# Setup reordering (image buffers, weight loads, QKV split) and the norm step handed over in half-chunks, in a raw Bass attention-plus-recurrence kernel

A Trainium2 kernel in raw Bass, reviewed for correctness before it was run.

## The reference

~~~python
import numpy as np
import jax
import jax.numpy as jnp
def _softmax(x, axis=-1):
    return jax.nn.softmax(x, axis=axis)
def _gelu(x):
    return jax.nn.gelu(x, approximate=True)
def _silu(x):
    return jax.nn.silu(x)
def _sigmoid(x):
    return jax.nn.sigmoid(x)
def _layernorm(x, axis=-1, eps=1e-05):
    m = jnp.mean(x, axis=axis, keepdims=True)
    v = jnp.var(x, axis=axis, keepdims=True)
    return (x - m) / jnp.sqrt(v + eps)
def _scatter_add(tgt, idx, src, axis=0):
    return tgt.at[idx].add(src)
def _segment_sum(src, seg, n):
    return jax.ops.segment_sum(src, seg, n)
kernel_name = 'mk_cond_resid_d2_seqx_r2_710a6b'
def setup_inputs(seed: int=0):
    np.random.seed(seed)
    _w = jnp.asarray
    def _rec_inputs():
        import jax
        import jax.numpy as jnp
        _rk = jax.random.key(seed)
        x = -0.0002919 + 1 * jax.random.normal(jax.random.fold_in(_rk, 1), (8, 512, 512), jnp.float32)
        _lenS = 512 - jax.random.randint(jax.random.fold_in(_rk, 7), (8,), 0, max(1, 512 // 4) + 1, jnp.int32)
        _lenS2 = 512 - jax.random.randint(jax.random.fold_in(_rk, 8), (8,), 0, max(1, 512 // 4) + 1, jnp.int32)
        cond_1024 = 0.0061147 + 1.02565 * jax.random.normal(jax.random.fold_in(_rk, 11), (8, 512), jnp.float32)
        _validS = jnp.arange(512)[None, :] < _lenS[:, None]
        _validS2 = jnp.arange(512)[None, :] < _lenS2[:, None]
        _causal = jnp.tril(jnp.ones((512, 512), dtype=bool))
        mask_Bx1x1xS_ff0 = jnp.where(jnp.ones((8, 1, 1, 512), dtype=bool), 0.0, -1000000000.0).astype(jnp.float32)
        return (x, cond_1024, mask_Bx1x1xS_ff0)
    x, cond_1024, mask_Bx1x1xS_ff0 = _rec_inputs()
    def _L0_cond_setup():
        import jax, jax.numpy as jnp
        import numpy as np
        EMBED = 512
        HEADS = 16
        HDIM = EMBED // HEADS
        MASK_OUT = -10000.0
        def _split_heads(t):
            B, T, _ = t.shape
            return t.reshape(B, T, HEADS, HDIM).transpose(0, 2, 1, 3)
        key = jax.random.key(seed)
        ks = jax.random.split(key, 12)
        B, S = (4, 1023)
        scale = 0.02
        return {'word_hidden_states': jax.random.normal(ks[0], (B, S, EMBED), jnp.float32), 'image_hidden_states': jax.random.normal(ks[1], (B, EMBED), jnp.float32), 'attention_mask': jnp.zeros((B, 1, 1, S), jnp.float32), 'c_attn_w': jax.random.normal(ks[2], (EMBED, 3 * EMBED), jnp.float32) * scale, 'c_attn_b': jnp.zeros((3 * EMBED,), jnp.float32), 'c_proj_w': jax.random.normal(ks[3], (EMBED, EMBED), jnp.float32) * scale, 'c_proj_b': jnp.zeros((EMBED,), jnp.float32), 'uk_w': jax.random.normal(ks[4], (EMBED, EMBED), jnp.float32) * scale, 'uk_b': jnp.zeros((EMBED,), jnp.float32), 'uv_w': jax.random.normal(ks[5], (EMBED, EMBED), jnp.float32) * scale, 'uv_b': jnp.zeros((EMBED,), jnp.float32)}
    _L0_cond_all = _L0_cond_setup()
    _L0_cond_in = {k: v for k, v in _L0_cond_all.items() if k in ('c_attn_w', 'c_attn_b', 'c_proj_w', 'c_proj_b', 'uk_w', 'uk_b', 'uv_w', 'uv_b')}
    del _L0_cond_all
    def _L1_cond_setup():
        import jax, jax.numpy as jnp
        import numpy as np
        N, T, D, H = (64, 256, 512, 512)
        key = jax.random.key(seed)
        k1, k2, k3, k4 = jax.random.split(key, 4)
        x = jax.random.normal(k1, (N, T, D), dtype=jnp.float32)
        h0 = jax.random.normal(k2, (N, H), dtype=jnp.float32)
        Wx = jax.random.normal(k3, (D, H), dtype=jnp.float32) / np.sqrt(D)
        Wh = jax.random.normal(k4, (H, H), dtype=jnp.float32) / np.sqrt(H)
        b = jnp.zeros((H,), dtype=jnp.float32)
        return {'x': x, 'h0': h0, 'Wx': Wx, 'Wh': Wh, 'b': b}
    _L1_cond_all = _L1_cond_setup()
    _L1_cond_in = {k: v for k, v in _L1_cond_all.items() if k in ('Wx', 'Wh', 'b')}
    del _L1_cond_all
    return {'x': x, 'cond_1024': cond_1024, 'mask_Bx1x1xS_ff0': mask_Bx1x1xS_ff0, 'L0_cond_c_attn_w': _L0_cond_in['c_attn_w'], 'L0_cond_c_attn_b': _L0_cond_in['c_attn_b'], 'L0_cond_c_proj_w': _L0_cond_in['c_proj_w'], 'L0_cond_c_proj_b': _L0_cond_in['c_proj_b'], 'L0_cond_uk_w': _L0_cond_in['uk_w'], 'L0_cond_uk_b': _L0_cond_in['uk_b'], 'L0_cond_uv_w': _L0_cond_in['uv_w'], 'L0_cond_uv_b': _L0_cond_in['uv_b'], 'L1_cond_Wx': _L1_cond_in['Wx'], 'L1_cond_Wh': _L1_cond_in['Wh'], 'L1_cond_b': _L1_cond_in['b']}
def reference(x, cond_1024, mask_Bx1x1xS_ff0, L0_cond_c_attn_w, L0_cond_c_attn_b, L0_cond_c_proj_w, L0_cond_c_proj_b, L0_cond_uk_w, L0_cond_uk_b, L0_cond_uv_w, L0_cond_uv_b, L1_cond_Wx, L1_cond_Wh, L1_cond_b):
    import jax
    import jax.numpy as jnp
    def _L0_cond_ref(word_hidden_states, image_hidden_states, attention_mask, c_attn_w, c_attn_b, c_proj_w, c_proj_b, uk_w, uk_b, uv_w, uv_b):
        import jax, jax.numpy as jnp
        import numpy as np
        EMBED = 512
        HEADS = 16
        HDIM = EMBED // HEADS
        MASK_OUT = -10000.0
        def _split_heads(t):
            B, T, _ = t.shape
            return t.reshape(B, T, HEADS, HDIM).transpose(0, 2, 1, 3)
        B, S, _ = word_hidden_states.shape
        qkv = word_hidden_states @ c_attn_w + c_attn_b
        q_word, k_word, v_word = jnp.split(qkv, 3, axis=-1)
        img = image_hidden_states[:, None, :]
        k_img = img @ uk_w.T + uk_b
        v_img = img @ uv_w.T + uv_b
        k = jnp.concatenate([k_img, k_word], axis=1)
        v = jnp.concatenate([v_img, v_word], axis=1)
        q = _split_heads(q_word)
        k = _split_heads(k)
        v = _split_heads(v)
        scores = jnp.einsum('bhqd,bhkd->bhqk', q, k) / jnp.sqrt(jnp.float32(HDIM))
        qi = jnp.arange(S)[:, None]
        kj = jnp.arange(S + 1)[None, :]
        causal = kj <= qi + 1
        scores = jnp.where(causal[None, None], scores, jnp.float32(MASK_OUT))
        zero_col = jnp.zeros(attention_mask.shape[:-1] + (1,), attention_mask.dtype)
        mask = jnp.concatenate([zero_col, attention_mask], axis=-1)
        scores = scores + mask
        attn = jax.nn.softmax(scores, axis=-1)
        out = jnp.einsum('bhqk,bhkd->bhqd', attn, v)
        out = out.transpose(0, 2, 1, 3).reshape(B, S, EMBED)
        out = out @ c_proj_w + c_proj_b
        return out
    def _L1_cond_ref(x, h0, Wx, Wh, b):
        import jax, jax.numpy as jnp
        import numpy as np
        N, T, D, H = (64, 256, 512, 512)
        xw = jnp.einsum('ntd,dh->nth', x, Wx) + b
        def step(prev_h, xw_t):
            next_h = jnp.tanh(prev_h @ Wh + xw_t)
            return (next_h, next_h)
        _, hs = jax.lax.scan(step, h0, jnp.swapaxes(xw, 0, 1))
        return jnp.swapaxes(hs, 0, 1)
    x = x + _L0_cond_ref(x, cond_1024, mask_Bx1x1xS_ff0, L0_cond_c_attn_w, L0_cond_c_attn_b, L0_cond_c_proj_w, L0_cond_c_proj_b, L0_cond_uk_w, L0_cond_uk_b, L0_cond_uv_w, L0_cond_uv_b)
    x = x + _L1_cond_ref(x, cond_1024, L1_cond_Wx, L1_cond_Wh, L1_cond_b)
    return x
_drawn_inputs = setup_inputs
def setup_inputs(seed=0):
    import zlib
    import numpy as np
    out = dict(_drawn_inputs(seed))
    spreads = {'L0_cond_c_attn_b': (0.0, 0.1),
     'L0_cond_c_proj_b': (0.0, 0.1),
     'L0_cond_uk_b': (0.0, 2.0),
     'L0_cond_uv_b': (0.0, 0.8),
     'L1_cond_b': (0.0, 0.1)}
    factors = {'L0_cond_uk_w': 8.0, 'L0_cond_uv_w': 7.353}
    for name, (base, spread) in spreads.items():
        noise = np.random.default_rng([zlib.crc32(name.encode()), seed]).standard_normal(out[name].shape)
        drawn = base * np.exp(spread * noise) if base else spread * noise
        out[name] = jnp.asarray(drawn.astype(out[name].dtype))
    for name, factor in factors.items():
        out[name] = (out[name] * factor).astype(out[name].dtype)
    return out
~~~

## The kernel before

This version passed the check below.

Parts that the change does not touch are left out, as marked.

~~~python
from contextlib import ExitStack
import concourse.bass as bass
from concourse import mybir
P = 128
Q = 32
B = 8
S = 512
D = 512
H = 16
DH = D // H
C = D // P
HC = H // C
BLOCKS = S // P
PAIRS = B // 2
UNITS = 2 * H
STEPS = S // (BLOCKS * PAIRS)
HALF = STEPS // 2
SCALE = DH ** -0.5
ROOT = DH ** 0.5
BANK = 512
KEYLAG = [4, 2, 2, 2]
PVLAG = [6, 4, 4, 4]
HELD_COLUMNS = 4 * S
HELD = [HELD_COLUMNS // (P * (p + 1)) for p in range(BLOCKS)]
TILES = [2 * (P + S) // (P * (p + 2)) for p in range(BLOCKS)]
F32 = mybir.dt.float32
F32R = mybir.dt.float32r
ALU = mybir.AluOpType
ACT = mybir.ActivationFunctionType
LEAD = 16
V_STORES = 32 * PAIRS * (BLOCKS - 1)
KQ_STORES = 16 * 6
WEIGHT_LOADS = 16 * 2
SETUP_LOADS = 16 * 11
WAITS = {("xt", 1), ("head", 1), ("norm", 1)}
# ... lines 36 to 79 left out
SIDE_JOBS = {"imgturn": "pimgt", "rowturn": "rbc"}
JOBS = ("xt", "q", "k", "v", "imgscore", "proj", "wx", "x1n", "out")
# ... lines 82 to 90 left out
def attention_recurrence(nc, x, cond, mask, w_qkv, b_qk, b_v, w_proj, b_proj, uk_w, uk_b, uv_w, uv_b,
                         w_x, w_h, b_h, ident_in, causal_in, headmask_in, out):
    JOB = [jobs(p) for p in range(BLOCKS + 1)]
# ... lines 94 to 96 left out
    with ExitStack() as ctx:
        def sb(name, shape, dt=F32):
            return ctx.enter_context(nc.sbuf_tensor(name, shape, dt))
        def sem(name):
            return ctx.enter_context(nc.semaphore(name))
# ... lines 102 to 145 left out
        dense = [ctx.enter_context(nc.psum_tensor(f"dense{i}", [P, BANK], F32)) for i in range(2)]
        scores = [ctx.enter_context(nc.psum_tensor(f"scores{i}", [P, BANK], F32)) for i in range(2)]
        turned = [ctx.enter_context(nc.psum_tensor(f"turned{i}", [P, BANK], F32)) for i in range(2)]
        pv = ctx.enter_context(nc.psum_tensor("pv", [P, BANK], F32))
        rec = ctx.enter_context(nc.psum_tensor("rec", [P, BANK], F32))
        kT_hi, kT_lo = attnT_hi, attnT_lo
        rinvx = x1nat[:, 0, :].rearrange("p (h q) -> p h q", h=H)
        rbc = x1nat[:, 1, :].rearrange("p (c q) -> p c q", c=C)
        headmask = qT[:, 0:2, :].rearrange("p a n -> p (a n)")
        cond_sb = osb[0:B, :]
        image_w = [wx, wh]
        xw_flat = xw[:].rearrange("p a b c e t -> p (a b c e t)")
        probs_flat = probs_held
        W2 = 3 * D // 2
        raw_qkv = [xw_flat[:, W2 * i:W2 * (i + 1)] for i in range(5)]
        raw_qkv += [probs_flat[:, 0:W2], x1T[:].rearrange("p f t -> p (f t)")[:, 0:W2],
                    msk[:].rearrange("p e n -> p (e n)")[:, 0:W2]]
        raw_proj = [vst[:, c // 2, 2 + c % 2, :] for c in range(C)]
        imgTx = rbc.rearrange("p f (b h) -> p f b h", b=B)
        pre_all = pre[:].rearrange("p f q -> p (f q)")
        x1kept = xw[:].rearrange("p a b f e t -> p a b (f e t)").rearrange(
            "p a b (k f e t) -> p a b k f e t", k=2, f=C, e=2)
        x1step = qT[:].rearrange("p f t -> p (f t)").rearrange("p (k f b t) -> p k f b t", k=2, f=C, b=B)
        kq_dram = nc.dram_tensor("kq_dram", [3, PAIRS, P, C, 2, P + S], F32, kind="Internal").ap()
        v_dram = nc.dram_tensor("v_dram", [B, S, D], F32, kind="Internal").ap()
        vimg_dram = nc.dram_tensor("vimg_dram", [B, H, D], F32, kind="Internal").ap()
        x1_dram = nc.dram_tensor("x1_dram", [B, S, D], F32, kind="Internal").ap()
# ... lines 173 to 242 left out
        def wait_copied(eng, p, r, name, i):
            n = JOB[p][name, i]
            eng.wait_ge(dense_copied[n % 2], since(r * (JOB[p]["count"] // 2) + (base[p] // 2 + n // 2 + 1)))
        def wait_bank(eng, p, r, name, i):
            n = JOB[p][name, i]
            eng.wait_ge(dense_copied[n % 2], since(r * (JOB[p]["count"] // 2) + (base[p] // 2 + n // 2)))
        def bank(p, name, i):
            return dense[JOB[p][name, i] % 2]
        def copied(p, name, i):
            return dense_copied[JOB[p][name, i] % 2]
        def staged_by(p, r):
            return r * 32 + 32 if p == 0 else r * 48 + (PAIRS * 32 + (p - 1) * PAIRS * 48 + 48)
        def step_count(p, r, s):
            return r * STEPS + ((p - 1) * PAIRS * STEPS + s)
        def rec_bank(p, i):
            return scores[0] if p == BLOCKS and i % 2 == 0 else rec
        def split_product(out, hi, lo, moving_hi, moving_lo, first, last):
            pe = nc.tensor
            pe.matmul(out, hi, moving_hi, start=first, stop=False)
            pe.matmul(out, hi, moving_lo, start=False, stop=False)
            return pe.matmul(out, lo, moving_hi, start=False, stop=last)
        def since(n):
            return n + LEAD
        def after_vimg(n):
            return n + 16
        def alone(eng):
            eng.nop(nofuse=True)
        block = ctx.enter_context(nc.Block())
        @block.sync
        def _(sp):
            for tile, a in ((ident[:], ident_in), (cond_sb, cond), (ukb[:], uk_b), (headmask, headmask_in),
                            (bv[:], uv_b.rearrange("(a n) -> a n", a=1).broadcast_to([P, D])),
                            (bqk[:], b_qk), (bproj[:], b_proj), (bx[:], b_h), (causal[:], causal_in),
                            (vst[:, 0, :, :], uk_w), (vst[:, 1, :, :], uv_w)):
                sp.dma_start(tile, a).then_inc(setup_loaded, 16)
            for i in range(2 * C):
                f, half = divmod(i, 2)
                sp.dma_start(raw_qkv[i], w_qkv[:, f, W2 * half:W2 * (half + 1)]).then_inc(qkv_loaded[i], 16)
            sp.wait_ge(setup_turned, 2 * C)
            for c in range(C):
                sp.dma_start(raw_proj[c], w_proj[:, c, :]).then_inc(proj_loaded, 16)
            sp.wait_ge(setup_product, 2)
            for tile, w in ((wx, w_x), (wh, w_h)):
                sp.dma_start(tile[:], w).then_inc(weights_loaded, 16)
            sp.wait_ge(image_ready, 1)
            sp.dma_start(bv[:], b_v.rearrange("(a n) -> a n", a=1).broadcast_to([P, D])).then_inc(bv_loaded, 16)
            for stored in (v_stored, x1_stored, out_stored):
                sp.wait_ge(stored, after_vimg(0))
            sp.wait_ge(low_ready, 2 * C)
            for p in range(BLOCKS):
                with sp.Fori(0, PAIRS) as r:
                    g = trip(p, r)
                    sp.wait_ge(attn_summed, since(g * 2))
                    for e in range(2):
                        sp.dma_start(xin[:, e, :], x[bass.ds(r * 2 + e, 1), P * p:P * p + P, :]).then_inc(x_loaded, 16)
                    sp.wait_ge(v_stored, after_vimg(g * 32) if p < BLOCKS - 1 else after_vimg(V_STORES))
                    for e in range(2):
                        batch = bass.ds(r * 2 + e, 1)
                        sp.dma_start(msk[:, e, 0:P * (p + 1)], mask[batch, 0, 0, 0:P * (p + 1)]
                                     .broadcast_to([P, P * (p + 1)])).then_inc(staged[e], 16)
                        sp.dma_start(vimg[:, e, :], vimg_dram[batch, :, :]).then_inc(staged[e], 16)
                        if p:
                            sp.dma_start(vst[:, e, 0:p, :], v_dram[batch, 0:P * p, :]
                                         .rearrange("a (n q) d -> a q n d", q=P)).then_inc(staged[e], 16)
                    for k in range(2 * C):
                        e, c = divmod(k, C)
                        if k < 2:
                            for name, parts, at in (("q", (qT_hi, qT_hi, qT_lo), 0),
                                                    ("k", (kT_hi, kT_lo, kT_hi), P * (p + 1))):
                                wait_copied(sp, p, r, name, 2 * k)
                                wait_copied(sp, p, r, name, 2 * k + 1)
                                alone(sp)
                                for part, src in enumerate(parts):
# ... lines 316 to 319 left out
                        if k in (0, 2):
                            sp.wait_ge(kq_stored[k // 2], g * KQ_STORES + KQ_STORES)
                            alone(sp)
                        sp.wait_ge(scores_ready, since(g * UNITS + HC * max(0, k - TILES[p] + 1)))
                        alone(sp)
                        for part in range(3):
                            sp.dma_start(heads_tile(p, k)[Q * part:Q * part + Q].bitcast(F32),
                                         kq_dram[part, bass.ds(r, 1), :, c, e, 0:P + P * (p + 1)]
                                         .rearrange("a (j d) t -> d (a j) t", d=Q)).then_inc(tile_loaded[k % TILES[p]], 16)
        @block.gpsimd
        def _(pool):
            for lead in [*dense_copied, *turned_copied, shifted_ready, turned_ready, pv_done, attn_summed,
                         attn_ready, scores_ready]:
                pool.sem_inc(lead, LEAD)
            pool.wait_ge(image_ready, 2)
            for rows, stored in ((slice(0, 3 * Q // 2), v_stored), (slice(3 * Q // 2, 3 * Q), x1_stored),
                                 (slice(3 * Q, P), out_stored)):
                pool.dma_start(vimg_dram.rearrange("b h d -> (b h) d")[rows, :], xin[rows, 0, :]).then_inc(stored, 16)
            pool.wait_ge(setup_loaded, SETUP_LOADS)
            def load_x1(p, r, k):
                pool.dma_start(x1out[:], x1_dram[:, bass.ds(r * STEPS + ((p - 1) * P + k * HALF), HALF), :]
                               ).then_inc(x1out_loaded, 16)
            for p in range(BLOCKS + 1):
                if p:
                    pool.wait_ge(x1_stored, after_vimg(p * PAIRS * 32))
                with pool.Fori(0, PAIRS) as r:
                    g = trip(p, r)
                    for kind, i in order(p):
                        if kind == "xt" and i == 0:
                            for e in range(2):
                                pool.wait_ge(staged[e], staged_by(p, r))
                                alone(pool)
                                pool.tensor_scalar(msk[:, e, 0:P * (p + 1)], msk[:, e, 0:P * (p + 1)], ROOT, None,
                                                   ALU.mult).then_inc(mask_scaled, 1)
                                pool.wait_ge(mask_scaled, g * 2 + (e + 1))
                                pool.tensor_tensor(msk[:, e, P * p:P * (p + 1)], msk[:, e, P * p:P * (p + 1)],
                                                   causal[:], ALU.add).then_inc(mask_ready, 1)
                        elif kind == "k" and i == C // 2:
                            wait_copied(pool, p, r, "q", C - 2)
                            wait_copied(pool, p, r, "q", C - 1)
                            alone(pool)
                            pool.tensor_tensor(qT[:], qT_hi[:].bitcast(F32), qT_lo[:].bitcast(F32), ALU.add).then_inc(q_whole, 1)
                        elif kind == "head" and i == 2 and p < BLOCKS - 1:
                            for e in range(2):
                                wait_copied(pool, p, r, "v", 2 + e)
                            alone(pool)
                            for e in range(2):
                                pool.dma_start(v_dram[bass.ds(r * 2 + e, 1), P * p:P * p + P, :],
                                               vst[:, e, p, :]).then_inc(v_stored, 16)
                        elif kind == "x1n":
                            wait_copied(pool, p, r, "x1n", i)
                            alone(pool)
                            pool.dma_start(x1_dram[bass.ds(r * 2 + i, 1), P * p:P * p + P, :],
                                           x1nat[:, i, :]).then_inc(x1_stored, 16)
                        elif kind == "step" and i == 0:
                            load_x1(p, r, 0)
                        elif kind == "out":
                            wait_copied(pool, p, r, "out", i)
                            alone(pool)
                            pool.dma_start(out[:, bass.ds(r * STEPS + ((p - 1) * P + i * HALF), HALF), :], osb[:]
                                           ).then_inc(out_stored, 16)
                            if i == 0:
                                load_x1(p, r, 1)
            pool.wait_ge(out_stored, after_vimg(16 * 2 * PAIRS * BLOCKS))
            pool.wait_ge(v_stored, after_vimg(V_STORES))
            pool.wait_ge(x1_stored, after_vimg(32 * PAIRS * BLOCKS))
        @block.scalar
        def _(act):
            for i in range(2 * C):
                f, half = divmod(i, 2)
                act.wait_ge(qkv_loaded[i], 16)
                act.copy(wqkv_hi[:, f, W2 * half:W2 * (half + 1)], raw_qkv[i]).then_inc(high_ready, 1)
            act.wait_ge(setup_loaded, SETUP_LOADS)
            act.wait_ge(proj_loaded, 16 * C)
            for c in range(C):
                act.copy(wproj_hi[:, c, :], raw_proj[c]).then_inc(high_ready, 1)
            for p in range(BLOCKS + 1):
                n = P * (p + 1)
                def head(r, u):
                    g = trip(p, r)
                    v = u - KEYLAG[p]
                    if 0 <= v < UNITS and v % 2:
                        act.wait_ge(turned_ready, since(g * UNITS + (v + 1)))
                        act.wait_ge(pv_done, since(g * UNITS + (v - 1)))
                        act.copy(probsT[:, 1, 0:n], turned[1][:, 0:n]).then_inc(turned_copied[1], 1)
                    if u < UNITS:
                        e, h = divmod(u, H)
                        act.wait_ge(shifted_ready, since(g * UNITS + (u + 1)))
                        act.activation(held(p)[:, u % HELD[p], :], held(p)[:, u % HELD[p], :], ACT.Exp, scale=-1.0,
                                       bias=nmax[:, e, h:h + 1], accum_out=rowsum[:, e, h:h + 1]).then_inc(probs_ready, 1)
                with act.Fori(0, PAIRS) as r:
                    g = trip(p, r)
                    for kind, i in order(p):
# ... lines 413 to 429 left out
                        elif kind == "imgturn":
                            wait_dense(act, p, r, "pimgt", i)
                            act.copy(pimgT[:], bank(p, "pimgt", i)[0:H, 0:P]).then_inc(copied(p, "pimgt", i), 1)
                        elif kind == "rowturn":
                            wait_dense(act, p, r, "rbc", i)
                            act.copy(x1nat[:, 1, :], bank(p, "rbc", i)[:, :]
                                     ).then_inc(copied(p, "rbc", i), 1)
                        elif kind == "norm":
                            for stored in kq_stored:
                                act.wait_ge(stored, g * KQ_STORES + KQ_STORES)
                            act.wait_ge(attn_ready, since(g * 2 + (i + 1)))
                            act.copy(attnT_hi[:, :, P * i:P * i + P], x1T[:, :, P * i:P * i + P]).then_inc(attn_high, 1)
                        elif kind == "wx":
                            wait_dense(act, p, r, "wx", i)
                            cells = xw[:, bass.ds(r, 1), :, i] if p % 2 == 0 else xw[:, :, bass.ds(r, 1), i]
                            act.activation(cells.rearrange("p a g e t -> p (a g) e t"),
                                           bank(p, kind, i)[:, 0:2 * P].rearrange("p (e g t) -> p g e t", e=2, g=PAIRS),
                                           ACT.Identity, bias=bx[:, i:i + 1]).then_inc(copied(p, kind, i), 1)
                        elif kind == "keep":
                            wait_copied(act, p, r, "proj", i)
                            alone(act)
# ... lines 451 to 453 left out
                        elif kind == "x1n":
                            wait_dense(act, p, r, "x1n", i)
                            act.copy(folded(x1nat[:, i, :]),
                                     bank(p, kind, i)[:, :].rearrange("p (f j c) -> p f j c", f=C, j=C)
                                     ).then_inc(copied(p, kind, i), 1)
                        elif kind == "step":
                            act.wait_ge(pre_ready, step_count(p, r, i) + 1)
                            act.activation(hist[:, i // HALF, :, :, i % HALF], pre[:, :, 0:B], ACT.Tanh).then_inc(h_ready, 1)
        @block.vector
        def _(dve):
            dve.memset(rec[:], 0.0).then_inc(zeroed, 1)
            dve.memset(kimg[:], 0.0).then_inc(zeroed, 1)
            dve.wait_ge(zeroed, 2)
            for e, banks in ((0, scores + turned), (1, dense + [pv, scores[1]])):
                for f in range(C):
                    dve.wait_ge(setup_turned, e * C + f + 1)
                    dve.tensor_copy(image_w[e][:, f, :], banks[f][:, :]).then_inc(setup_copied, 1)
            dve.wait_ge(setup_turned, 2 * C + 1)
            dve.tensor_copy(imgT[:], scores[0][:, 0:C * B].rearrange("p (f b) -> p f b", f=C)).then_inc(setup_copied, 1)
            dve.tensor_copy(hist[:, 1, :, :, HALF - 1],
                            scores[0][:, 0:C * B].rearrange("p (f b) -> p f b", f=C)).then_inc(h_ready, 1)
            dve.wait_ge(setup_copied, 2 * C + 1)
            dve.tensor_copy(imgTx, imgT[:].unsqueeze(3).broadcast_to([P, C, B, H])).then_inc(setup_copied, 1)
            dve.wait_ge(setup_product, 1)
            for j in range(HC):
                rows = slice(Q * j, Q * j + Q)
                dve.tensor_tensor(kimg[rows, :, :, j], scores[1][rows, 0:C * B].rearrange("p (c b) -> p c b", c=C),
                                  ukb[rows, :].unsqueeze(2).broadcast_to([Q, C, B]), ALU.add).then_inc(kimg_ready, 1)
            dve.wait_ge(setup_product, 2)
            dve.tensor_tensor(xin[:, 1, :], turned[0][:, :], bv[:], ALU.add).then_inc(image_ready, 1)
            dve.wait_ge(image_ready, 1)
            dve.tensor_tensor(xin[:, 0, :], xin[:, 1, :], headmask, ALU.mult).then_inc(image_ready, 1)
            for i in range(2 * C):
                f, half = divmod(i, 2)
                part = slice(W2 * half, W2 * (half + 1))
                dve.wait_ge(high_ready, i + 1)
                dve.tensor_tensor(wqkv_lo[:, f, part], raw_qkv[i], wqkv_hi[:, f, part].bitcast(F32), ALU.subtract
                                  ).then_inc(low_ready, 1)
            for c in range(C):
                dve.wait_ge(high_ready, 2 * C + c + 1)
                dve.tensor_tensor(wproj_lo[:, c, :], raw_proj[c], wproj_hi[:, c, :].bitcast(F32), ALU.subtract
                                  ).then_inc(low_ready, 1)
            for p in range(BLOCKS + 1):
                n = P * (p + 1)
                if p == BLOCKS:
                    dve.wait_ge(x1_kept, C * PAIRS)
                elif p:
                    for i in range(2):
                        dve.wait_ge(dense_copied[i], since(base[p] // 2))
                def head(r, u):
                    g = trip(p, r)
                    if u < UNITS:
                        e, h = divmod(u, H)
                        dve.wait_ge(scores_ready, since(g * UNITS + (u + 1)))
                        dve.wait_ge(turned_ready, since(g * UNITS + (u - HELD[p] + 1)))
                        if h == 0:
                            dve.wait_ge(mask_ready, g * 2 + (e + 1))
# ... lines 511 to 516 left out
                    if 0 <= v < UNITS and v % 2 == 0:
                        dve.wait_ge(turned_ready, since(g * UNITS + (v + 1)))
                        dve.wait_ge(pv_done, since(g * UNITS + (v - 1)))
                        dve.tensor_copy(probsT[:, 0, 0:n], turned[0][:, 0:n]).then_inc(turned_copied[0], 1)
                def set_out(r, half):
                    alone(dve)
                    dve.tensor_copy(x1step[:, half].rearrange("p f b t -> p f (b t)")
                                    .rearrange("p f (g u) -> p g f u", g=PAIRS),
                                    x1kept[:, bass.ds(r, 1), :, half].rearrange("p a g f e t -> p (a g) f (e t)")
                                    ).then_inc(x1_set_out[half], 1)
                with dve.Fori(0, PAIRS) as r:
                    g = trip(p, r)
                    for kind, i in order(p):
# ... lines 530 to 535 left out
                        if kind in ("q", "k"):
# ... lines 537 to 539 left out
                            dve.scalar_tensor_tensor(out=lo[:, i, :], in0=bank(p, kind, i)[:, 0:2 * P],
                                                     scalar=bqk[:, t, i:i + 1], in1=hi[:, i, :].bitcast(F32),
                                                     op0=ALU.add, op1=ALU.subtract).then_inc(copied(p, kind, i), 1)
                        elif kind == "v":
                            wait_dense(dve, p, r, "v", i)
                            if i == 0:
                                dve.wait_ge(v_stored, after_vimg(g * 32) if p < BLOCKS - 1 else after_vimg(V_STORES))
                                dve.wait_ge(bv_loaded, 16)
                            e, half = divmod(i, 2)
                            cols = slice(half * D // 2, (half + 1) * D // 2)
# ... lines 550 to 558 left out
                        elif kind == "imgprob":
                            dve.wait_ge(shifted_ready, since(g * UNITS + (i + 1) * H))
                            dve.tensor_tensor(dimg[:, i, :], nmax[:, i, :], nimg[:, i, :], ALU.subtract
                                              ).then_inc(dimg_ready, 1)
                        elif kind == "imgturn":
# ... lines 564 to 567 left out
                            dve.wait_ge(total_ready, g * 2 + (i + 1))
                            dve.reciprocal(rinv[:, i, :], total[:, i, :]).then_inc(recip_ready, 1)
                            dve.wait_ge(recip_ready, g * 2 + (i + 1))
                            dve.wait_ge(x1_stored, after_vimg(g * 32))
                            dve.tensor_copy(rinvx, rinv[:, i, :].unsqueeze(2).broadcast_to([P, H, Q])
                                            ).then_inc(rinv_ready, 1)
                        elif kind == "norm":
                            dve.wait_ge(attn_summed, since(g * 2 + (i + 1)))
                            wait_copied(dve, p, r, "rbc", i)
                            mine = slice(P * i, P * i + P)
                            dve.tensor_tensor(x1T[:, :, mine], pv[:, :].rearrange("p (c q) -> p c q", c=C),
                                              rbc, ALU.mult).then_inc(attn_ready, 1)
                            dve.wait_ge(attn_high, g * 2 + (i + 1))
                            dve.tensor_tensor(attnT_lo[:, :, mine], x1T[:, :, mine], attnT_hi[:, :, mine].bitcast(F32),
                                              ALU.subtract).then_inc(attn_split, 1)
                        elif kind == "proj":
                            wait_dense(dve, p, r, "proj", i)
                            dve.scalar_tensor_tensor(out=x1T[:, i, :], in0=bank(p, kind, i)[:, 0:2 * P],
                                                     scalar=bproj[:, i:i + 1], in1=xT_hi[:, i, :].bitcast(F32),
                                                     op0=ALU.add, op1=ALU.add).then_inc(x1_begun, 1)
                            dve.wait_ge(x1_begun, g * C + (i + 1))
                            dve.tensor_tensor(x1T[:, i, :], x1T[:, i, :], xT_lo[:, i, :].bitcast(F32), ALU.add
                                              ).then_inc(copied(p, kind, i), 1)
                        elif kind == "step":
# ... lines 592 to 597 left out
                            if p == BLOCKS:
                                dve.tensor_tensor(pre[:, :, 0:B], pre[:, :, 0:B],
                                                  bx[:].unsqueeze(2).broadcast_to([P, C, B]), ALU.add).then_inc(pre_ready, 1)
                                if i == 0:
                                    set_out(r, 1)
                            else:
                                cells = xw[:, :, bass.ds(r, 1), :, :, i] if p % 2 else xw[:, bass.ds(r, 1), :, :, :, i]
                                sums = pre[:, :, 0:B].rearrange("p f (b e) -> p f b e", e=2)
                                dve.tensor_tensor(sums, sums, cells.rearrange("p a g f e -> p f (a g) e"),
                                                  ALU.add).then_inc(pre_ready, 1)
                        elif kind == "out":
                            o = r * 2 + ((p - 1) * PAIRS * 2 + i)
                            wait_dense(dve, p, r, "out", i)
                            dve.wait_ge(x1out_loaded, o * 16 + 16)
                            dve.wait_ge(out_stored, after_vimg(o * 16))
                            dve.tensor_tensor(folded(osb[:]),
                                              bank(p, kind, i)[:, :].rearrange("p (f j c) -> p f j c", f=C, j=C),
                                              folded(x1out[:]), ALU.add).then_inc(copied(p, kind, i), 1)
        @block.tensor
        def _(pe):
# ... lines 618 to 630 left out
            for c in range(C):
                for f in range(C):
                    last = pe.matmul(scores[1][:, B * c:B * c + B], image_w[0][:, f, P * c:P * c + P], imgT[:, f, :],
                                     start=f == 0, stop=f == C - 1)
            last.then_inc(setup_product, 1)
            pe.wait_ge(setup_copied, 2 * C + 2)
            for f in range(C):
                last = pe.matmul(turned[0][:, :], rbc[:, f, :], image_w[1][:, f, :],
                                 start=f == 0, stop=f == C - 1)
            last.then_inc(setup_product, 1)
            pe.wait_ge(image_ready, 2)
            pe.wait_ge(kimg_ready, HC)
            pe.wait_ge(h_ready, 1)
            pe.wait_ge(zeroed, 2)
            pe.wait_ge(low_ready, 2 * C)
            for p in range(BLOCKS + 1):
                n = P * (p + 1)
                def head(r, u):
                    g = trip(p, r)
                    if u < UNITS:
                        e, h = divmod(u, H)
                        c, j = divmod(h, HC)
                        if h == 0:
                            pe.wait_ge(staged[e], staged_by(p, r))
                        k = C * e + c
                        if j == 0:
                            pe.wait_ge(tile_loaded[k % TILES[p]], tile_loads(p, r, k))
                        pe.wait_ge(shifted_ready, since(g * UNITS + (u - 1)))
                        pe.matmul(scores[u % 2][:, 0:n], heads_tile(p, k)[0:3 * Q, j, 0:P],
                                  heads_tile(p, k)[0:3 * Q, j, P:P + n], start=True, stop=True
                                  ).then_inc(scores_ready, 1)
                    if KEYLAG[p] <= u < UNITS + KEYLAG[p]:
                        v = u - KEYLAG[p]
                        pe.wait_ge(probs_ready, g * UNITS + (v + 1))
                        pe.wait_ge(turned_copied[v % 2], since(g * H + (v // 2)))
                        for k in range(p + 1):
                            last = pe.transpose(turned[v % 2][:, P * k:P * k + P], held(p)[:, v % HELD[p], P * k:P * k + P], ident[:])
                        last.then_inc(turned_ready, 1)
                    if u >= PVLAG[p]:
                        v = u - PVLAG[p]
                        e, h = divmod(v, H)
                        c, j = divmod(h, HC)
                        pe.wait_ge(turned_copied[v % 2], since(g * H + (v // 2 + 1)))
                        if h == 0:
                            pe.wait_ge(attn_ready, since(g * 2 + e))
                        for k in range(p + 1):
                            last = pe.matmul(pv[Q * j:Q * j + Q, P * c:P * c + P], vst[:, e, k, DH * h:DH * h + DH],
                                             probsT[:, v % 2, P * k:P * k + P], start=c == 0 and k == 0, stop=False,
                                             skip_group_check=True)
                        last.then_inc(pv_done, 1)
                with pe.Fori(0, PAIRS) as r:
                    g = trip(p, r)
                    for kind, i in order(p):
                        if kind in JOBS and kind != "out":
                            wait_bank(pe, p, r, kind, i)
                            d = bank(p, kind, i)
                        if kind == "xt":
                            pe.wait_ge(x_loaded, g * 32 + 32)
                            for f in range(C):
                                last = pe.transpose(d[:, P * f:P * f + P], xin[:, i, P * f:P * f + P], ident[:])
                            last.then_inc(dense_ready, 1)
                        elif kind in ("q", "k"):
                            if kind == "q" and i == 0:
                                wait_copied(pe, p, r, "xt", 0)
                                wait_copied(pe, p, r, "xt", 1)
                            w0 = D * (kind == "k") + P * i
                            for f in range(C):
                                last = split_product(d[:, 0:2 * P], wqkv_hi[:, f, w0:w0 + P], wqkv_lo[:, f, w0:w0 + P],
                                                     xT_hi[:, f, :], xT_lo[:, f, :], f == 0, f == C - 1)
                            last.then_inc(dense_ready, 1)
                        elif kind == "v":
                            e, half = divmod(i, 2)
                            w0 = 2 * D + half * D // 2
                            for f in range(C):
                                last = split_product(d[:, 0:D // 2], xT_hi[:, f, P * e:P * e + P], xT_lo[:, f, P * e:P * e + P],
# ... lines 706 to 720 left out
                        elif kind == "rowturn":
                            pe.wait_ge(rinv_ready, g * 2 + (i + 1))
                            wait_bank(pe, p, r, "rbc", i)
                            for c in range(C):
                                last = pe.transpose(bank(p, "rbc", i)[:, P * c:P * c + P],
                                                    rinvx[:, HC * c:HC * c + HC, :].rearrange("p j q -> p (j q)"),
                                                    ident[:])
                            last.then_inc(dense_ready, 1)
                        elif kind == "norm":
                            wait_copied(pe, p, r, "pimgt", i)
                            for c in range(C):
                                last = pe.matmul(pv[:, P * c:P * c + P], vimg[:, i, P * c:P * c + P], pimgT[:],
                                                 start=False, stop=True, skip_group_check=True)
                            last.then_inc(attn_summed, 1)
                        elif kind == "proj":
                            if i == 0:
                                pe.wait_ge(attn_split, g * 2 + 2)
                                pe.wait_ge(low_ready, 3 * C)
                            for c in range(C):
                                last = split_product(d[:, 0:2 * P], wproj_hi[:, c, P * i:P * i + P],
                                                     wproj_lo[:, c, P * i:P * i + P], attnT_hi[:, c, :],
                                                     attnT_lo[:, c, :], c == 0, c == C - 1)
                            last.then_inc(dense_ready, 1)
                        elif kind == "wx":
                            if i == 0:
                                pe.wait_ge(weights_loaded, WEIGHT_LOADS)
                                wait_copied(pe, p, r, "proj", C - 2)
                                wait_copied(pe, p, r, "proj", C - 1)
                            for f in range(C):
# ... lines 750 to 785 left out
def kernel(x, cond_1024, mask_Bx1x1xS_ff0, L0_cond_c_attn_w, L0_cond_c_attn_b, L0_cond_c_proj_w,
# ... lines 787 to 819 left out
    aps = {name: nc.dram_tensor(name, a.shape, mybir.dt.from_np(a.dtype), kind="ExternalInput").ap()
           for name, a in arrays.items()}
    out = nc.dram_tensor("out", (B, S, D), F32, kind="ExternalOutput").ap()
# ... lines 823 to 825 left out
~~~

## The change

The change shortens the setup and the serial tail of each trip. Image values move out of `xin` into idle parts of `qT` and `x1nat`, so the first `x` loads can start at once. The late reloads of `bv`, `wx` and `wh` go to the Pool queue, and the QKV low-part subtraction fills the Vector engine's waits for the image products. In the norm step the product, the high copy and the low subtraction work on two chunk pairs, so Vector, Scalar and Tensor overlap and `proj` starts on chunks 0 and 1 while chunks 2 and 3 are still being split.

~~~diff
--- before.py
+++ after.py
@@ -151,8 +151,10 @@
         kT_hi, kT_lo = attnT_hi, attnT_lo
         rinvx = x1nat[:, 0, :].rearrange("p (h q) -> p h q", h=H)
         rbc = x1nat[:, 1, :].rearrange("p (c q) -> p c q", c=C)
         headmask = qT[:, 0:2, :].rearrange("p a n -> p (a n)")
+        vimg_all = qT[:, 2:4, :].rearrange("p a n -> p (a n)")
+        vimg_heads = x1nat[:, 0, :]
         cond_sb = osb[0:B, :]
         image_w = [wx, wh]
         xw_flat = xw[:].rearrange("p a b c e t -> p (a b c e t)")
         probs_flat = probs_held
@@ -260,8 +262,10 @@
             pe = nc.tensor
             pe.matmul(out, hi, moving_hi, start=first, stop=False)
             pe.matmul(out, hi, moving_lo, start=False, stop=False)
             return pe.matmul(out, lo, moving_hi, start=False, stop=last)
+        def chunk_halves(e):
+            return [(slice(None), slice(C // 2 * k, C // 2 * (k + 1)), slice(P * e, P * e + P)) for k in range(2)]
         def since(n):
             return n + LEAD
         def after_vimg(n):
             return n + 16
@@ -280,22 +284,18 @@
                 sp.dma_start(raw_qkv[i], w_qkv[:, f, W2 * half:W2 * (half + 1)]).then_inc(qkv_loaded[i], 16)
             sp.wait_ge(setup_turned, 2 * C)
             for c in range(C):
                 sp.dma_start(raw_proj[c], w_proj[:, c, :]).then_inc(proj_loaded, 16)
-            sp.wait_ge(setup_product, 2)
-            for tile, w in ((wx, w_x), (wh, w_h)):
-                sp.dma_start(tile[:], w).then_inc(weights_loaded, 16)
-            sp.wait_ge(image_ready, 1)
-            sp.dma_start(bv[:], b_v.rearrange("(a n) -> a n", a=1).broadcast_to([P, D])).then_inc(bv_loaded, 16)
-            for stored in (v_stored, x1_stored, out_stored):
-                sp.wait_ge(stored, after_vimg(0))
-            sp.wait_ge(low_ready, 2 * C)
             for p in range(BLOCKS):
                 with sp.Fori(0, PAIRS) as r:
                     g = trip(p, r)
                     sp.wait_ge(attn_summed, since(g * 2))
                     for e in range(2):
                         sp.dma_start(xin[:, e, :], x[bass.ds(r * 2 + e, 1), P * p:P * p + P, :]).then_inc(x_loaded, 16)
+                    if p == 0:
+                        sp.wait_ge(low_ready, 2 * C)
+                        for stored in (v_stored, x1_stored, out_stored):
+                            sp.wait_ge(stored, after_vimg(0))
                     sp.wait_ge(v_stored, after_vimg(g * 32) if p < BLOCKS - 1 else after_vimg(V_STORES))
                     for e in range(2):
                         batch = bass.ds(r * 2 + e, 1)
                         sp.dma_start(msk[:, e, 0:P * (p + 1)], mask[batch, 0, 0, 0:P * (p + 1)]
@@ -333,9 +333,12 @@
                 pool.sem_inc(lead, LEAD)
             pool.wait_ge(image_ready, 2)
             for rows, stored in ((slice(0, 3 * Q // 2), v_stored), (slice(3 * Q // 2, 3 * Q), x1_stored),
                                  (slice(3 * Q, P), out_stored)):
-                pool.dma_start(vimg_dram.rearrange("b h d -> (b h) d")[rows, :], xin[rows, 0, :]).then_inc(stored, 16)
+                pool.dma_start(vimg_dram.rearrange("b h d -> (b h) d")[rows, :], vimg_heads[rows, :]).then_inc(stored, 16)
+            pool.dma_start(bv[:], b_v.rearrange("(a n) -> a n", a=1).broadcast_to([P, D])).then_inc(bv_loaded, 16)
+            for tile, w in ((wx, w_x), (wh, w_h)):
+                pool.dma_start(tile[:], w).then_inc(weights_loaded, 16)
             pool.wait_ge(setup_loaded, SETUP_LOADS)
             def load_x1(p, r, k):
                 pool.dma_start(x1out[:], x1_dram[:, bass.ds(r * STEPS + ((p - 1) * P + k * HALF), HALF), :]
                                ).then_inc(x1out_loaded, 16)
@@ -436,10 +439,11 @@
                                      ).then_inc(copied(p, "rbc", i), 1)
                         elif kind == "norm":
                             for stored in kq_stored:
                                 act.wait_ge(stored, g * KQ_STORES + KQ_STORES)
-                            act.wait_ge(attn_ready, since(g * 2 + (i + 1)))
-                            act.copy(attnT_hi[:, :, P * i:P * i + P], x1T[:, :, P * i:P * i + P]).then_inc(attn_high, 1)
+                            for k, mine in enumerate(chunk_halves(i)):
+                                act.wait_ge(attn_ready, since(g * 4 + (i * 2 + k + 1)))
+                                act.copy(attnT_hi[mine], x1T[mine]).then_inc(attn_high, 1)
                         elif kind == "wx":
                             wait_dense(act, p, r, "wx", i)
                             cells = xw[:, bass.ds(r, 1), :, i] if p % 2 == 0 else xw[:, :, bass.ds(r, 1), i]
                             act.activation(cells.rearrange("p a g e t -> p (a g) e t"),
@@ -460,8 +464,14 @@
                             act.wait_ge(pre_ready, step_count(p, r, i) + 1)
                             act.activation(hist[:, i // HALF, :, :, i % HALF], pre[:, :, 0:B], ACT.Tanh).then_inc(h_ready, 1)
         @block.vector
         def _(dve):
+            def split_qkv(i):
+                f, half = divmod(i, 2)
+                part = slice(W2 * half, W2 * (half + 1))
+                dve.wait_ge(high_ready, i + 1)
+                dve.tensor_tensor(wqkv_lo[:, f, part], raw_qkv[i], wqkv_hi[:, f, part].bitcast(F32), ALU.subtract
+                                  ).then_inc(low_ready, 1)
             dve.memset(rec[:], 0.0).then_inc(zeroed, 1)
             dve.memset(kimg[:], 0.0).then_inc(zeroed, 1)
             dve.wait_ge(zeroed, 2)
             for e, banks in ((0, scores + turned), (1, dense + [pv, scores[1]])):
@@ -473,23 +483,21 @@
             dve.tensor_copy(hist[:, 1, :, :, HALF - 1],
                             scores[0][:, 0:C * B].rearrange("p (f b) -> p f b", f=C)).then_inc(h_ready, 1)
             dve.wait_ge(setup_copied, 2 * C + 1)
             dve.tensor_copy(imgTx, imgT[:].unsqueeze(3).broadcast_to([P, C, B, H])).then_inc(setup_copied, 1)
+            for i in range(C):
+                split_qkv(i)
             dve.wait_ge(setup_product, 1)
             for j in range(HC):
                 rows = slice(Q * j, Q * j + Q)
                 dve.tensor_tensor(kimg[rows, :, :, j], scores[1][rows, 0:C * B].rearrange("p (c b) -> p c b", c=C),
                                   ukb[rows, :].unsqueeze(2).broadcast_to([Q, C, B]), ALU.add).then_inc(kimg_ready, 1)
+            for i in range(C, 2 * C):
+                split_qkv(i)
             dve.wait_ge(setup_product, 2)
-            dve.tensor_tensor(xin[:, 1, :], turned[0][:, :], bv[:], ALU.add).then_inc(image_ready, 1)
+            dve.tensor_tensor(vimg_all, turned[0][:, :], bv[:], ALU.add).then_inc(image_ready, 1)
             dve.wait_ge(image_ready, 1)
-            dve.tensor_tensor(xin[:, 0, :], xin[:, 1, :], headmask, ALU.mult).then_inc(image_ready, 1)
-            for i in range(2 * C):
-                f, half = divmod(i, 2)
-                part = slice(W2 * half, W2 * (half + 1))
-                dve.wait_ge(high_ready, i + 1)
-                dve.tensor_tensor(wqkv_lo[:, f, part], raw_qkv[i], wqkv_hi[:, f, part].bitcast(F32), ALU.subtract
-                                  ).then_inc(low_ready, 1)
+            dve.tensor_tensor(vimg_heads, vimg_all, headmask, ALU.mult).then_inc(image_ready, 1)
             for c in range(C):
                 dve.wait_ge(high_ready, 2 * C + c + 1)
                 dve.tensor_tensor(wproj_lo[:, c, :], raw_proj[c], wproj_hi[:, c, :].bitcast(F32), ALU.subtract
                                   ).then_inc(low_ready, 1)
@@ -573,14 +581,16 @@
                                             ).then_inc(rinv_ready, 1)
                         elif kind == "norm":
                             dve.wait_ge(attn_summed, since(g * 2 + (i + 1)))
                             wait_copied(dve, p, r, "rbc", i)
-                            mine = slice(P * i, P * i + P)
-                            dve.tensor_tensor(x1T[:, :, mine], pv[:, :].rearrange("p (c q) -> p c q", c=C),
-                                              rbc, ALU.mult).then_inc(attn_ready, 1)
-                            dve.wait_ge(attn_high, g * 2 + (i + 1))
-                            dve.tensor_tensor(attnT_lo[:, :, mine], x1T[:, :, mine], attnT_hi[:, :, mine].bitcast(F32),
-                                              ALU.subtract).then_inc(attn_split, 1)
+                            for k, mine in enumerate(chunk_halves(i)):
+                                chunks = mine[1]
+                                dve.tensor_tensor(x1T[mine], pv[:, :].rearrange("p (c q) -> p c q", c=C)[:, chunks, :],
+                                                  rbc[:, chunks, :], ALU.mult).then_inc(attn_ready, 1)
+                            for k, mine in enumerate(chunk_halves(i)):
+                                dve.wait_ge(attn_high, g * 4 + (i * 2 + k + 1))
+                                dve.tensor_tensor(attnT_lo[mine], x1T[mine], attnT_hi[mine].bitcast(F32),
+                                                  ALU.subtract).then_inc(attn_split, 1)
                         elif kind == "proj":
                             wait_dense(dve, p, r, "proj", i)
                             dve.scalar_tensor_tensor(out=x1T[:, i, :], in0=bank(p, kind, i)[:, 0:2 * P],
                                                      scalar=bproj[:, i:i + 1], in1=xT_hi[:, i, :].bitcast(F32),
@@ -641,9 +651,8 @@
             pe.wait_ge(image_ready, 2)
             pe.wait_ge(kimg_ready, HC)
             pe.wait_ge(h_ready, 1)
             pe.wait_ge(zeroed, 2)
-            pe.wait_ge(low_ready, 2 * C)
             for p in range(BLOCKS + 1):
                 n = P * (p + 1)
                 def head(r, u):
                     g = trip(p, r)
@@ -671,9 +680,9 @@
                         e, h = divmod(v, H)
                         c, j = divmod(h, HC)
                         pe.wait_ge(turned_copied[v % 2], since(g * H + (v // 2 + 1)))
                         if h == 0:
-                            pe.wait_ge(attn_ready, since(g * 2 + e))
+                            pe.wait_ge(attn_ready, since(g * 4 + e * 2))
                         for k in range(p + 1):
                             last = pe.matmul(pv[Q * j:Q * j + Q, P * c:P * c + P], vst[:, e, k, DH * h:DH * h + DH],
                                              probsT[:, v % 2, P * k:P * k + P], start=c == 0 and k == 0, stop=False,
                                              skip_group_check=True)
@@ -692,8 +701,9 @@
                         elif kind in ("q", "k"):
                             if kind == "q" and i == 0:
                                 wait_copied(pe, p, r, "xt", 0)
                                 wait_copied(pe, p, r, "xt", 1)
+                                pe.wait_ge(low_ready, 2 * C)
                             w0 = D * (kind == "k") + P * i
                             for f in range(C):
                                 last = split_product(d[:, 0:2 * P], wqkv_hi[:, f, w0:w0 + P], wqkv_lo[:, f, w0:w0 + P],
                                                      xT_hi[:, f, :], xT_lo[:, f, :], f == 0, f == C - 1)
@@ -733,11 +743,12 @@
                                                  start=False, stop=True, skip_group_check=True)
                             last.then_inc(attn_summed, 1)
                         elif kind == "proj":
                             if i == 0:
-                                pe.wait_ge(attn_split, g * 2 + 2)
                                 pe.wait_ge(low_ready, 3 * C)
                             for c in range(C):
+                                if i == 0 and c % 2 == 0:
+                                    pe.wait_ge(attn_split, g * 4 + (3 + c // 2))
                                 last = split_product(d[:, 0:2 * P], wproj_hi[:, c, P * i:P * i + P],
                                                      wproj_lo[:, c, P * i:P * i + P], attnT_hi[:, c, :],
                                                      attnT_lo[:, c, :], c == 0, c == C - 1)
                             last.then_inc(dense_ready, 1)
~~~

## The check

The check is the build for the chip, then a run in the instruction-level simulator with its race detector on. The run must end, and the outputs must be finite and agree with the reference within bounds. The ways it can end:

A. it passes
B. a data race: two accesses to the same memory (SBUF, PSUM or DRAM) that nothing orders, a PSUM bank conflict among them
C. a semaphore race: a wait that different increments can meet, or an increment or clear that is not ordered with a wait and can change what the wait sees
D. deadlock or hang: instructions wait on each other for ever, whether the build finds the cycle, the simulator stops, or the run times out
E. NaN or inf turns up in an output or on the way
F. wrong values: finite, but they differ from the reference by more than the check allows
G. a read of memory that was never written or still holds another tile's data, or an access out of bounds
H. the build refuses the kernel: no space, an operand or instruction that the hardware rules do not allow, or a check of the builder such as low-precision accumulation
I. the chip stops the program with an error

## The review, before the run

**`x1nat[:, 0, :]` as `vimg_heads` (least trusted).** DVE writes it, and three Pool DMAs read it, signalling `v_stored`, `x1_stored` and `out_stored`. The next writer is DVE's `rinvx` copy in `imgturn`, whose own wait is on `x1_stored` (16 at g=0, rows 48–95).
- Rows 0–47: DVE already passed `dve.wait_ge(v_stored, after_vimg(g * 32) ...)` at `v` 0.
- Rows 96–127: DVE has no direct wait on `out_stored`. SP waits all three at p=0 before issuing the mask loads. Pool then waits `staged` and raises `mask_ready`, which DVE awaits at the first head, before `imgturn`. The order is transitive but complete.
- `imgTx` sits in `x1nat[:, 1, :]`, so the two do not overlap.

**`qT[:, 2:4, :]` as `vimg_all`.** The view has 512 columns, and `headmask` holds the other half. DVE reads it back after `image_ready` 1. Pool's first `qT` write follows its own wait for `image_ready` 2.

**`xin`.** No setup code shown uses it any more. Inside the loop the first `x` load waits only for the lead on `attn_summed`, and PE transposes only after `image_ready` 2 and `x_loaded`.

**`msk` (holds `raw_qkv[7]`).** SP still waits `low_ready` 8 before overwriting it. Each low subtraction follows the ACT copy through `high_ready`.

**`bv`, `wx`, `wh` on Pool.** Pool has waited `image_ready` 2. DVE raises that after `setup_product` 2 and after reading the old `bv`, so PE's reads of both image weights are over. Consumers still wait `bv_loaded` 16 and `weights_loaded` 32. These are plain same-dtype copies, so the Pool queue can take them.

**Weight split.** All eight `split_qkv` calls precede `image_ready` in DVE order, so PE's pre-loop wait already implies `low_ready` 8. The wait at `q` 0 is redundant but correct.

**Setup deadlock.** DVE's added `high_ready` waits need ACT, which needs only the QKV loads that SP has already issued. The copies PE needs (`setup_copied` 10) come before the splits. SP's waits on the stores need Pool, which needs DVE, and neither needs SP's loop. No cycle.

**Norm counts.**
- `attn_ready` rises 4 per trip above the lead of 16. ACT waits 16+4g+1..4. PE reuses `pv` at 16+4g for e=0 and 16+4g+2 for e=1, so both halves of the earlier batch have been read.
- `attn_high` runs 4g+1..4 and DVE waits the matching value.
- `attn_split` increments in the order (batch 0, half 0), (0,1), (1,0), (1,1). Chunks 0–1 need 4g+3 and chunks 2–3 need 4g+4, which is `3 + c//2`. Later `proj` columns follow in PE order.

**Overlap inside norm.** ACT reads `x1T` chunks 0–1 while DVE writes chunks 2–3; PE reads `attnT` chunks 0–1 while DVE writes chunks 2–3 of `attnT_lo`. These are disjoint. `kT_hi`/`kT_lo` share `attnT`, but ACT waits both `kq_stored` counts first, and DVE's `attnT_lo` write follows `attn_high`. `proj` overwrites `x1T` only after `dense_ready`, which needs every split.

**`rbc`.** ACT's rewrite for the second batch follows DVE's `rinv_ready` and PE's transposes, hence both products.

**Repeated low waits in the p=0 loop.** In trip 1, SP waits `x1_stored` ≥ 16 while trip 0's stores may be landing. SP saw 16 in trip 0, and each later increment follows an engine wait on the first 16, so no other increment can meet it. The same holds for `v_stored`; `out_stored` does not rise during p=0.

**Shapes and hardware rules.** `chunk_halves` gives [128, 2, 128] on every operand. Each product has one PSUM input, as the Trainium skill page "PSUM — Partial Sum Buffer" requires of VectorE. The arithmetic per element is unchanged.

A remaining risk is an omitted line that still waits `attn_ready`, `attn_high` or `attn_split` with the old count. Every visible user is converted, and no omitted step evidently needs one.

A 0.86, B 0.05, C 0.03, D 0.02, E 0.005, F 0.015, G 0.005, H 0.01, I 0.005

Forecast: A

## The result

The version passed the check.

## Which parts matter

Each of these was run through the same check:

- the change without its part at lines 284 to 298 (from `sp.wait_ge(setup_product, 2)`) of the kernel before: failed with a data race ("RaceCondition: Single-core race (core 0) / WRITE(bv) without proper synchronization with prior op WRITE(bv) that updates bv_loaded to 16, but this WRITE only waited on bv_loaded >= 0. Both are SDMA packets (numbered per (queue, engine) ring, over the whole run, in the order their producers registered them): prior is packets on HWDGE queue of SP (qSPDynamicHW) engines 0,1,2,3,4,5,6,7,8,9,10,11,12,13,14,15 (#25 on engine 0); current is packets on SWDGE queue 0 (qPoolDynamic) engines 0,1,2,3,4,5,6,7,8,9,10,11,12,13,14,15 (#3 on engine 0): different DMA queu")
- the change without its part at lines 577 to 645 (from `mine = slice(P * i, P * i + P)`) of the kernel before: deadlocked ("DeadlockException: Deadlock detected! / simulate(): machine quiescent with 11 timeline(s) still parked — deadlock: /   core 0 I-1237: parked on SemWait { wait: SyncWait { sync_type: semaphore, id: 134, ant_name: Some("dense_copied0"), wait_mode: sem_ge_reg, wait_value: None, wait_reg: Some("Pool_tmp_1234") }, receive_overhead_ns: 8 }")

## Why

**Half-chunk handover.** Three counters doubled from two to four increments per trip, and producers and consumers changed together.
- DVE raises `attn_ready` once per half product, and ACT waits `since(g * 4 + (i * 2 + k + 1))`. In trip g=0 that is 17, 18, 19, 20 over a lead of 16.
- PE starts batch 1 in `pv` only at `since(g * 4 + e * 2)`, which is 18. DVE has then read both halves of batch 0. The slip `g * 4 + e` would admit PE at 17, with the second half of `pv` still to be read (not run).
- `attn_split` rises as batch 0 half 0, batch 0 half 1, batch 1 half 0, batch 1 half 1. Chunks 0 and 1 of both batches are ready at 3, and chunks 2 and 3 at 4, which is `g * 4 + (3 + c // 2)`.
- `proj` column 0 raises `dense_ready` only after waiting for the fourth split. DVE therefore overwrites `x1T` after every read of it in norm.

The run without the DVE part deadlocked. That part also spans the removal of PE's early `low_ready` wait. The wait is already implied by `image_ready` 2, so it should not matter.

With the old DVE code, norm 0 raises `attn_ready` once, to 17. ACT copies one half and parks at 18. PE, at the first head of batch 1, also waits for 18. The next increment is in DVE's norm 1, which first waits `attn_summed` 18. PE raises that in its own norm 1, which adds onto batch 1's `pv` sums and so stands after the parked wait. PE waits for DVE and DVE for PE. This chain is counted from the code. The tool text names only a Pool instruction parked on `dense_copied0`, one of eleven parked timelines, and does not say which Pool line it is.

**`bv`, `wx` and `wh` reloaded from Pool.** Pool waits `image_ready` 2 first. DVE raises it after `setup_product` 2 and after reading the old `bv`, so neither PE's reads of the image weights nor DVE's read of `bv` is outstanding. This is safe only because SP's reloads were deleted. The run that kept SP's block raced. The Pool queue's `bv` write was #3 on engine 0, after the three `vimg_dram` stores, and nothing ordered it against SP's write that takes `bv_loaded` to 16. Both writes would also have counted into the same `bv_loaded`.

**`xin` freed for early `x` loads.** The image rows moved to `vimg_all` in `qT` and `vimg_heads` in `x1nat`. Pool's first `qT` write follows its `image_ready` 2 wait. For `vimg_heads`, three stores read the rows and DVE's `rinvx` copy overwrites them.
- DVE waits `v_stored` at `v` 0 and `x1_stored` just before its `rinvx` copy.
- For `out_stored`, SP waits under `if p == 0:` before the mask loads, and the order continues through `staged` and `mask_ready` to DVE.

**QKV split moved earlier.** Each `split_qkv` waits `high_ready`. SP still waits `low_ready` 8 before loading `msk`, which holds `raw_qkv[7]`. All eight splits precede `image_ready` in DVE order.

**Not settled.** No run isolates the buffer moves, the relocated SP waits or the split order. They rest on the code and on the full version passing with the race detector on. Whether the kernel became faster is not shown.

## On a chip

The pass says nothing of the gain on a chip. The reloads now go through the Pool queue, and the Trainium skill page "SBUF — State Buffer" says descriptor generation there waits while VectorE runs a 2-port mode, so they could land later; their consumers wait `bv_loaded` and `weights_loaded`, so this affects time and not values. No chip run is shown.

## The review in hindsight

The forecast was right. The deciding steps were the counts in "Norm counts", with 4 per trip on each of the three semaphores and `3 + c//2` matched to the order of increments, and the Pool order "DVE raises that after `setup_product` 2 and after reading the old `bv`". The two partial runs fail in these same two areas once the change is only half applied.

The place named as least trusted, `x1nat[:, 0, :]`, was closed with a transitive chain through `out_stored`, `staged` and `mask_ready`. Neither partial run tests it, so of the runs only the clean race-detector pass supports that reasoning.

One small gap: the paragraph on `bv`, `wx`, `wh` orders Pool's writes after the old readers but never says that SP's own reloads of the same tiles are gone. The diff shows the deletion. The run that kept them shows that this deletion is what prevents a write-write race.

## What to carry to other kernels

When a handover is split into more pieces, recount every producer and consumer of its semaphores together; one engine left on the old count per trip deadlocked this kernel. When a load moves to another queue, check that the old one is deleted: two writes of one buffer from two DMA queues, with no wait between them, are a race. The instruction named in a deadlock message may be only a downstream waiter, so place the waits in code order to find the cycle.
